# A change to a kernel

A Trainium2 kernel in raw Bass. Each change is traced through the code before it is run; then its result is given, and at the end why.

## The inputs

The reference program's inputs, by name, type and shape:

~~~text
L0_attn_x: float32 [16, 512, 128]
L0_attn_Wq: float32 [128, 128]
L0_attn_bq: float32 [128]
L0_attn_Wk: float32 [128, 128]
L0_attn_bk: float32 [128]
L0_attn_Wv: float32 [128, 128]
L0_attn_bv: float32 [128]
L0_attn_Wo: float32 [128, 128]
L0_attn_bo: float32 [128]
L0_attn_relative_k: float32 [255, 8]
L0_attn_relative_v: float32 [255, 8]
L0_ffn_router_w: float32 [128, 8]
L0_ffn_router_b: float32 [8]
L0_ffn_w1: float32 [8, 128, 256]
L0_ffn_b1: float32 [8, 256]
L0_ffn_w2: float32 [8, 256, 128]
L0_ffn_b2: float32 [8, 128]
L0_ffn_sw1: float32 [2, 128, 256]
L0_ffn_sb1: float32 [2, 256]
L0_ffn_sw2: float32 [2, 256, 128]
L0_ffn_sb2: float32 [2, 128]
~~~

## The kernel

This version passes the check below. Parts that the changes do not touch are left out, as marked.

~~~python
import math
from contextlib import ExitStack
import numpy as np
import concourse.bass as bass
from concourse import mybir
F32 = mybir.dt.float32
F16 = mybir.dt.float16
U32 = mybir.dt.uint32
U8 = mybir.dt.uint8
ALU = mybir.AluOpType
ACT = mybir.ActivationFunctionType
AX_X = mybir.AxisListType.X
P = 128
B, L, D = 16, 512, 128
H, DK = 16, 8
# ... lines 16 to 20 left out
PAIRS = B // 2
TOK = 2 * L
QT = 4
QUADS = 8
ROWS = QT * QUADS
STEPS = L // ROWS
RT = L // P
TILES = STEPS * QUADS
REL_K = 3 * QT * DK
RK_COLS = 2 * L - QT
RV_COLS = (L - ROWS) + L
# ... lines 32 to 34 left out
ROUNDS = 2
IN_ROUND = QUADS // ROUNDS
TR_BANKS = (0, 4, 5, 6)
PIECE_BANK = 1
# ... lines 39 to 41 left out
FAR = 2
FAR_COLS = (RT - FAR) * P
KEYS = L + FAR_COLS
START = 1
W_SCALE = 64.0
LOOK = 2
SLOTS = 4
# ... lines 49 to 59 stand in the diff
                  sw1, sw2, sb2, b1_cols, consts, rel_scratch, out):
    with ExitStack() as ctx:
        def sb(name, shape, dt=F32):
            return ctx.enter_context(nc.sbuf_tensor(name, shape, dt))
        def sem(name):
            return ctx.enter_context(nc.semaphore(name))
        ps = ctx.enter_context(nc.psum_tensor("ps", [P, 8, 512], F32))
        x_pair = sb("x_pair", [P, 8, D])
# ... lines 68 to 73 left out
        identh = sb("identh", [P, P], F16)
# ... lines 75 to 79 left out
        bq_row, bv_row, rv_last_row = (rows_s[:, i, :] for i in range(3))
# ... lines 81 to 86 left out
        w2_h, w2_l = (sb(n, [P, EXPERTS, 2, D], F16) for n in ("w2_h", "w2_l"))
        b1_s = sb("b1_s", [P, EXPERTS, 2])
# ... lines 89 to 95 stand in the diff
        rstd = sb("rstd", [P, 8])
        xn_t = sb("xn_t", [P, TOK])
        q_hi, q_lo = (sb(n, [P, TOK], F16) for n in ("q_hi", "q_lo"))
        k_lo = sb("k_lo", [P, 2, KEYS], F16)
        q_twice = sb("q_twice", [P, 2, TOK], F16)
        q_f = sb("q_f", [P, TOK])
# ... lines 102 to 105 left out
        v_s = sb("v_s", [P, 8, D])
        v_far = sb("v_far", [P, 2, RT - FAR, D])
        q_split = sb("q_split", [P, 2, H, 3, QT, DK], F16)
        q_rel = sb("q_rel", [REL_K, P, 4, DK], F16)
# ... lines 110 to 119 left out
        probs_t = [sb(f"probs_t{i}", [P, QUADS, RT, P]) for i in range(2)]
# ... lines 121 to 129 left out
        q_nat = x_pair[:].rearrange("p (b t) d -> p b (t d)", b=2)
# ... lines 131 to 151 left out
        loaded, w_loaded, ffn_loaded = sem("loaded"), sem("w_loaded"), sem("ffn_loaded")
        w_high, w_low = sem("w_high"), sem("w_low")
        setup_dve = sem("setup_dve")
        setup_pool = sem("setup_pool")
        x_landed, q_copies_landed, k_copies_landed = sem("x_landed"), sem("q_copies_landed"), sem("k_copies_landed")
        x_batch_landed = sem("x_batch_landed")
# ... lines 158 to 165 stand in the diff
        tr_done, evac_act, evac_dve = sem("tr_done"), sem("evac_act"), sem("evac_dve")
        av_done, rel_reduced, step_link = sem("av_done"), sem("rel_reduced"), sem("step_link")
        rel_tr, rel_t_ready = sem("rel_tr"), sem("rel_t_ready")
        rel_stored = (sem("rel_stored_even"), sem("rel_stored_odd"))
        rel_landed, rel_nat_tr, o_ready, wo_done = sem("rel_landed"), sem("rel_nat_tr"), sem("o_ready"), sem("wo_done")
        inv_t_done, pool_link = sem("inv_t_done"), sem("pool_link")
        spread_ready = sem("spread_ready")
        ffn_link, x1_var, x1_rstd = sem("ffn_link"), sem("x1_var"), sem("x1_rstd")
        hn_ready, hn_tr, h_ready = sem("hn_ready"), sem("hn_tr"), sem("h_ready")
        h_low, hid_high, hid_low = sem("h_low"), sem("hid_high"), sem("hid_low")
        gate_done, gap_ready, e_gap_ready, comb_ready = sem("gate_done"), sem("gap_ready"), sem("e_gap_ready"), sem("comb_ready")
        comb_tr, comb_t_ready, bias_done, bias_added = sem("comb_tr"), sem("comb_t_ready"), sem("bias_done"), sem("bias_added")
        up_done, gelu_done, down_done, y_used = sem("up_done"), sem("gelu_done"), sem("down_done"), sem("y_used")
        final_ready, stored = sem("final_ready"), sem("stored")
# ... lines 180 to 186 stand in the diff
        KEY_COPIES = 12
# ... lines 188 to 194 stand in the diff
        counted_back = (down_done, hid_low)
        block = ctx.enter_context(nc.Block())
        def bank_h(bank, n):
            return ps[:, bank, :].bitcast(F16)[:, 0:n]
        @block.sync
        def _(sp):
# ... lines 201 to 234 left out
            def store_rel(pair, row, s):
                sp.wait_ge(rel_t_ready, START + pair * STEPS + s + 1)
                for half in range(2):
                    cols = slice((2 * s + half) * P, (2 * s + half + 1) * P)
                    sp.dma_start(rel_scratch[bass.ds(row, 32), cols], rel_t[32 * half:32 * half + 32, s % 2, :]).then_inc(rel_stored[s % 2], 16)
            def copy_queries(pair, first):
                if not first:
                    sp.wait_ge(stat_ready, START + pair * STEPS * STAT_OPS - 1)
                sp.wait_ge(hi_ready, START + pair * 4 + 4)
# ... lines 244 to 256 stand in the diff
                    sp.dma_start(k_swap[parity][64 - 64 * half:128 - 64 * half, b, :], k_hi[parity][64 * half:64 * half + 64, b, :]).then_inc(k_copies_landed, 16)
            def pair_windows(pair, parity, first, ahead):
                row = sp.snap(sp.to_reg(pair * 32))
                if not first:
# ... lines 261 to 263 left out
                for s in range(STEPS):
                    if s:
                        value_window(pair, s - 1)
                    elif not first:
                        value_window(pair - 1, STEPS - 1)
                    if s >= 3:
# ... lines 270 to 288 stand in the diff
            rel_rows = rel_scratch.rearrange("(b h) (t p d) -> b t p h d", h=H, p=P, d=DK)
            batch_rows = x.rearrange("(n t p) d -> n p t d", t=TPB, p=P)
            def load_rel(b):
                sp.dma_start(x_batch, batch_rows[bass.ds(b, 1), :, :, :].rearrange("n p t d -> (n p) t d")).then_inc(x_batch_landed, 16)
                for t in range(TPB):
                    sp.dma_start(rel_nat[:, t, :, :], rel_rows[bass.ds(b, 1), t, :, :, :].rearrange("b p h d -> (b p) h d")).then_inc(rel_landed, 16)
# ... lines 295 to 326 left out
        def _(pool):
# ... lines 328 to 330 left out
            nc.gpsimd.memset(comb[:], 1.0 / NS / W_SCALE).then_inc(setup_pool, 1)
            pool.wait_ge(setup_pool, SETUP_POOL)
# ... lines 333 to 338 stand in the diff
                                        rows.unsqueeze(3).broadcast_to([P, 4, ROWS, DK]),
                                        mask8h[:].unsqueeze(1).unsqueeze(1).broadcast_to([P, 4, ROWS, DK]), ALU.mult).then_inc(stat_ready, 1)
# ... lines 341 to 354 left out
            def pair_steps(pair, first, ahead):
                pool.wait_ge(q_copies_landed, START + (pair + 1) * COPIES * 16)
                for s in range(STEPS):
                    if s >= 2 or not first:
                        pool.wait_ge(score_done, START + (pair * STEPS + s - 1) * QUADS)
                    spread_high(s)
                    spread_low(s)
# ... lines 362 to 371 stand in the diff
                pair_steps(2 * i + 2, False, True)
            pair_steps(PAIRS - 1, False, False)
            def deviations_after(b):
                pool.wait_ge(x1_var, START + b + 1)
                nc.gpsimd.tensor_tensor(rstd[:, 0:TPB], var_eps[:, 0:TPB], half_pow[:, 0:TPB], ALU.pow).then_inc(pool_link, 1)
# ... lines 377 to 401 left out
        def _(act):
            def rows_t(pair, half, bank):
# ... lines 404 to 410 stand in the diff
                plain = q_f[:, b * L:(b + 1) * L]
# ... lines 412 to 436 stand in the diff
                for i in range(IN_ROUND):
                    q = IN_ROUND * j + i
# ... lines 439 to 441 left out
            def score_round(pair, parity, s, j, first, ahead):
                exponentials(pair, parity, s, j, first)
                piece = piece_in(s, j, ahead)
                for b in range(2):
                    if piece == f"rows{b}":
                        rows_t(pair + 1, b, PIECE_BANK)
                    if piece == f"keys{b}":
                        plain_keys(pair + 1, b, PIECE_BANK)
                    if piece == f"queries{b}":
# ... lines 451 to 471 stand in the diff
                nc.scalar.activation(high[:], weights, ACT.Copy, scale=W_SCALE).then_inc(w_high, 1)
            def pair_steps(pair, parity, first, ahead):
                if not first:
# ... lines 475 to 478 left out
            def normalised(b, slot):
                act.wait_ge(x1_rstd, START + b + 1)
                for t in range(TPB):
                    last = nc.scalar.activation(x1[:, t, :], acc[:, slot, t, :], ACT.Identity, bias=shift[:, t:t + 1], scale=rstd[:, t:t + 1])
                last.then_inc(hn_ready, 1)
# ... lines 484 to 516 left out
            for b in range(2):
                queries(0, b, 4 + b)
                high_queries(0, b)
# ... lines 520 to 526 stand in the diff
            pair_steps(0, 0, True, True)
            for i in range(PAIRS // 2 - 1):
# ... lines 529 to 539 left out
        def _(dve):
            class Links:
                def __init__(self, semaphore, before):
                    self.semaphore, self.before, self.n = semaphore, before, 0
# ... lines 544 to 546 left out
                def wait(self):
                    dve.wait_ge(self.semaphore, START + self.before + self.n)
# ... lines 549 to 611 stand in the diff
                nc.vector.tensor_tensor(v_masked[:], ps[:, AV_BANK, 0:256].rearrange("p (c h) -> p c h", h=4),
                                        m4.unsqueeze(1).broadcast_to([P, 2 * ROWS, 4]), ALU.mult).then_inc(step_link, 1)
                nc.vector.tensor_tensor(r_masked[:], ps[:, AV_BANK, 256:512].rearrange("p (g l h) -> p g l h", l=QT, h=DK),
                                        m4.unsqueeze(1).unsqueeze(3).broadcast_to([P, 8, QT, DK]), ALU.mult).then_inc(step_link, 1)
            def reduce_values(pair, s):
                dve.wait_ge(step_link, START + (pair * STEPS + s) * STEP_LINKS + 1)
                for b in range(2):
                    nc.vector.tensor_reduce(attn_t[:, bass.ds(pair * TOK + b * L + s * ROWS, ROWS)],
                                            v_masked[:, b * ROWS:(b + 1) * ROWS, :], op=ALU.add, axis=AX_X)
            def reduce_relative(pair, s):
                dve.wait_ge(step_link, START + (pair * STEPS + s) * STEP_LINKS + 2)
                dve.wait_ge(rel_tr, START + pair * STEPS + s)
                nc.vector.tensor_reduce(rel_o[:, 0:2, :].rearrange("p a (g h) -> p (a g) h", h=DK), r_masked[:].rearrange("p g l h -> p g h l"),
                                        op=ALU.add, axis=AX_X).then_inc(rel_reduced, 1)
            def rel_out(pair, s):
                dve.wait_ge(rel_tr, START + pair * STEPS + s + 1)
                dve.wait_ge(rel_stored[s % 2], START + pair * STEPS * 16 + s // 2 * 32)
# ... lines 629 to 676 stand in the diff
                    nc.vector.tensor_tensor(spread_rows[b], head_rows[:, b, :].unsqueeze(1).unsqueeze(3).broadcast_to([P, QT, H, DK]),
                                            m4.unsqueeze(2).unsqueeze(3).broadcast_to([P, QT, H, DK]), ALU.mult).then_inc(spread_ready, 1)
            def reciprocals(pair, parity):
                dve.wait_ge(exp_done, START + (pair + 1) * TILES)
                nc.vector.reciprocal(inv_all[:, bass.ds(pair * STEPS * QUADS, STEPS * QUADS)], row_sum[parity][:]).then_inc(inv_done, 1)
# ... lines 682 to 690 stand in the diff
                reduce_values(pair, s - 1)
                rel_out(pair, s - 1)
# ... lines 693 to 799 left out
            def setup():
                dve.wait_ge(loaded, 16 * LOADS)
                nc.vector.tensor_copy(mask8h[:], const[:, M8:M8 + DK]).then_inc(setup_dve, 1)
                nc.vector.tensor_copy(mask4h[:], m4.unsqueeze(2).broadcast_to([P, QT, DK])).then_inc(setup_dve, 1)
                nc.vector.tensor_copy(identh[:], ident).then_inc(setup_dve, 1)
# ... lines 805 to 832 stand in the diff
            for i in range(PAIRS // 2 - 1):
# ... lines 834 to 836 left out
            nc.vector.tensor_scalar(b2_s[:], b2_s[:], W_SCALE, None, ALU.mult).then_inc(w_low, 1)
# ... lines 838 to 845 left out
        def _(pe):
# ... lines 847 to 849 left out
            def piece_read(pair, piece):
# ... lines 851 to 857 left out
                elif piece == "keys1":
                    pe.wait_ge(k_ready, START + ahead * 2 + 2)
                elif piece == "queries0":
                    pe.wait_ge(q_ready, START + ahead * 2 + 1)
                elif piece == "queries1":
                    pe.wait_ge(q_ready, START + ahead * 2 + 2)
                elif piece == "natural0":
# ... lines 865 to 878 stand in the diff
                if j == ROUNDS - 1:
                    pe.wait_ge(stat_ready, START + (pair * STEPS + s + 2) * STAT_OPS)
# ... lines 881 to 897 left out
            def project_keys(pair, b, bank):
                pe.wait_ge(xn_t_ready, START + pair * 2 + b + 1)
                nc.tensor.matmul(ps[:, bank, :], wk_s[:], xn_t[:, b * L:(b + 1) * L], start=True, stop=True).then_inc(proj_done, 1)
            def project_queries(pair, b, bank):
                nc.tensor.matmul(ps[:, bank, :], wq_s[:], xn_t[:, b * L:(b + 1) * L], start=True, stop=True).then_inc(proj_done, 1)
            def natural_queries(pair, b, bank):
                pe.wait_ge(q_ready, START + pair * 2 + b + 1)
# ... lines 905 to 918 stand in the diff
                                            start=True, stop=True)
                last.then_inc(proj_done, 1)
            def group_keys(rows, group):
                start = min(group, RT - FAR) * P
# ... lines 923 to 961 left out
                            relative_terms(s, q)
# ... lines 963 to 972 stand in the diff
                        else:
# ... lines 974 to 982 stand in the diff
                        elif not first:
                            evacuated(pair - 1, STEPS - 1, IN_ROUND + last_q)
                    for rt in range(RT):
                        if here and (q % IN_ROUND, rt) == (IN_ROUND - 1, RT - 1):
                            next_scores_wait(*here)
                        last = nc.tensor.transpose(ps[:, bank, rt * P:(rt + 1) * P], probs[:, q, rt * P:(rt + 1) * P], ident)
                    last.then_inc(tr_done, 1)
            def value_products(pair, s, b):
                group = s // GROUP_STEPS
                if b == 0:
                    evacuated(pair, s, QUADS - 3)
                    evacuated(pair, s, QUADS - 1)
                    pe.wait_ge(rel_reduced, START + pair * STEPS + s)
# ... lines 996 to 1002 stand in the diff
                        cols = probs_t[s % 2][:, :, rt, at:at + 32].rearrange("p q (l h) -> p q l h", l=QT)[:, :, :, (g % 2) * 4:(g % 2) * 4 + 4]
                        values = v_far[:, b, block - FAR, :] if far else v_s[:, b * 4 + block, :]
                        nc.tensor.matmul(ps[32 * g:32 * g + 32, AV_BANK, b * P:(b + 1) * P], values[:, 32 * g:32 * g + 32], cols,
                                         start=rt == 0, stop=rt == RT - 1, skip_group_check=True)
# ... lines 1007 to 1020 left out
            def score_round(pair, parity, s, j, first, ahead):
                scores(parity, s, j)
                trailing = s - 2 + j
# ... lines 1024 to 1032 left out
                for b in range(2):
                    if piece == f"values{b}":
                        project_values(pair, b, PIECE_BANK)
                    if piece == f"rows{b}":
                        rows_t(pair + 1, b, PIECE_BANK)
                    if piece == f"keys{b}":
                        project_keys(pair + 1, b, PIECE_BANK)
                    if piece == f"queries{b}":
# ... lines 1041 to 1059 stand in the diff
            def last_step(pair):
# ... lines 1061 to 1067 stand in the diff
                value_products(pair, s, 0)
                relative_products(pair, s, 0)
# ... lines 1070 to 1117 left out
            def up(b, slot, e):
                if e == 0:
                    pe.wait_ge(h_low, START + b + 1)
                for k in range(2):
                    pe.wait_ge(gelu_done, START + b * 20 + (e * 2 + k - 1 if e else 0))
                    cols = slice(k * P, (k + 1) * P)
# ... lines 1124 to 1163 left out
            pe.wait_ge(setup_dve, SETUP_DVE)
            for b in range(2):
                project_keys(0, b, 2 + b)
            for b in range(2):
# ... lines 1168 to 1176 stand in the diff
            nc.tensor.transpose(ps[:, TR_BANKS[1], 0:P], ident, ident)
            pair_steps(0, 0, True, True)
            for i in range(PAIRS // 2 - 1):
# ... lines 1180 to 1193 left out
def relative_windows(table_k, table_v):
# ... lines 1195 to 1198 left out
    rows, cols = np.arange(QT)[:, None], np.arange(RK_COLS)[None, :]
    keys = table_k[at(cols - (L - QT) - rows)]
    rk = np.ascontiguousarray(keys.transpose(0, 2, 1).reshape(QT * DK, RK_COLS))
    part, cols = np.arange(P)[:, None], np.arange(RV_COLS)[None, :]
# ... lines 1203 to 1241 left out
~~~

## The check

Each version is built for the chip and then run in the instruction-level simulator with its race detector on. The run must end, and the outputs must be finite and agree with the reference within bounds. A version can fail by a data race, a semaphore race, a deadlock, NaN or inf, wrong values, a read of memory that it has not written, or a refusal by the build. The simulator fills memory that was never written with NaN and refuses most reads of bytes that still belong to an earlier tile.

## Change 1, to the kernel above

~~~diff
--- before.py
+++ after.py
@@ -49,11 +49,12 @@
 M4, M16, IOTA, M8 = 0, 4, 20, 28
 IDENT = 36
 CONSTS = IDENT + P
-AHEAD = {(8, 0): "rows0", (8, 1): "rows1", (9, 0): "keys0", (9, 1): "keys1", (11, 0): "queries0", (11, 1): "queries1",
-         (12, 0): "natural0", (12, 1): "natural1", (14, 1): "relative0", (15, 0): "relative1"}
+AHEAD = {(8, 0): "rows0", (8, 1): "rows1", (9, 0): "keys0", (9, 1): "keys1", (11, 1): "queries0", (12, 0): "natural0",
+         (12, 1): "queries1", (13, 0): "natural1", (13, 1): "relative00", (14, 0): "relative01", (14, 1): "relative10",
+         (15, 0): "relative11"}
 OWN = {(0, 1): "values0", (1, 0): "values1"}
-def tr_bank(q, piece):
-    return TR_BANKS[3 if piece and piece.startswith("relative") and q % IN_ROUND == 0 else q % IN_ROUND]
+def tr_bank(q):
+    return TR_BANKS[q % IN_ROUND]
 def piece_in(s, j, ahead):
     return OWN.get((s, j)) or (AHEAD.get((s, j)) if ahead else None)
 def attention_ffn(nc, x, w_qkv, cols, rows, wo_t, bo, rk_win, rv_win, rw, rb, w1, w2, b2,
@@ -89,7 +90,7 @@
         b2_s = sb("b2_s", [EXPERTS, D])
         half_pow = sb("half_pow", [P, 8])
         e_const = sb("e_const", [P, TPB])
-        settled = sb("settled", [P, 1])
+        settled, settled_rows = sb("settled", [P, 1]), sb("settled_rows", [P, 4])
         stats = sb("stats", [P, 8, 6])
         mv = sb("mv", [P, 8, 2])
         var_eps = sb("var_eps", [P, 8])
@@ -158,8 +159,10 @@
         var_ready, rstd_ready, xn_ready, xn_tr = sem("var_ready"), sem("rstd_ready"), sem("xn_ready"), sem("xn_tr")
         xn_t_ready, proj_done, hi_ready = sem("xn_t_ready"), sem("proj_done"), sem("hi_ready")
         q_ready, k_ready, nat_ready = sem("q_ready"), sem("k_ready"), sem("nat_ready")
+        nat_tr, q_split_low, v_ready = sem("nat_tr"), sem("q_split_low"), sem("v_ready")
         dve_link, ln_link = sem("dve_link"), sem("ln_link")
-        operands_ready, q_split_ready, q_rel_tr = sem("operands_ready"), sem("q_split_ready"), sem("q_rel_tr")
+        k_low_ready, q_low_ready, v_far_ready = sem("k_low_ready"), sem("q_low_ready"), sem("v_far_ready")
+        q_split_ready, q_rel_tr = sem("q_split_ready"), sem("q_rel_tr")
         q_rel_ready = sem("q_rel_ready")
         stat_ready, rv_landed = sem("stat_ready"), sem("rv_landed")
         score_done, max_done, exp_done, inv_done = sem("score_done"), sem("max_done"), sem("exp_done"), sem("inv_done")
@@ -180,7 +183,7 @@
         LOADS = 5
         W_LOADS = 6
         FFN_LOADS = 7
-        SETUP_DVE = 10
+        SETUP_DVE = 9
         SETUP_POOL = 4
         STAT_OPS = 4
         COPIES = 8
@@ -188,7 +191,7 @@
         counted = (bias_added, h_low, hid_high, ln_link, q_copies_landed, k_copies_landed, x_batch_landed, av_done, bias_done, comb_ready, comb_t_ready, comb_tr, dve_link,
                    e_gap_ready, evac_act, evac_dve, exp_done, ffn_link, final_ready, gap_ready, gate_done,
                    gelu_done, h_ready, hi_ready, hn_ready, hn_tr, inv_done, max_done,
-                   o_ready, operands_ready, proj_done, q_ready, k_ready, nat_ready, q_rel_ready, q_rel_tr, q_split_ready, rel_reduced, rel_landed,
+                   o_ready, k_low_ready, q_low_ready, v_far_ready, proj_done, q_ready, k_ready, nat_ready, nat_tr, q_split_low, v_ready, q_rel_ready, q_rel_tr, q_split_ready, rel_reduced, rel_landed,
                    rel_nat_tr, *rel_stored, rel_t_ready, rel_tr, rstd_ready, rv_landed, score_done,
                    stat_ready, step_link, stored, tr_done, up_done, var_ready, pool_link, spread_ready, inv_t_done,
                    wo_done, x1_rstd, x1_var, xn_ready, xn_t_ready, xn_tr, y_used)
@@ -244,13 +247,13 @@
                 for half in range(2):
                     for copy in range(2):
                         sp.dma_start(q_twice[64 * copy:64 * copy + 64, half, :], q_hi[64 * half:64 * half + 64, :]).then_inc(q_copies_landed, 16)
-                sp.wait_ge(operands_ready, START + pair * 6 + 4)
+                sp.wait_ge(q_low_ready, START + pair * 2 + 2)
                 for odd in range(2):
                     for half in range(2):
                         at = 64 * (half ^ odd)
                         sp.dma_start(q_lo_pair[at:at + 64, odd, :], q_lo[64 * half:64 * half + 64, :]).then_inc(q_copies_landed, 16)
             def copy_keys(pair, parity, b):
-                sp.wait_ge(operands_ready, START + pair * 6 + b + 1)
+                sp.wait_ge(k_low_ready, START + pair * 2 + b + 1)
                 for half in range(2):
                     for piece, source in enumerate((k_hi[parity], k_lo)):
                         sp.dma_start(k_both[parity][64 * piece:64 * piece + 64, half, b, :], source[64 * half:64 * half + 64, b, :]).then_inc(k_copies_landed, 16)
@@ -270,19 +273,18 @@
                         store_rel(pair, row, s - 3)
                     elif not first:
                         store_rel(pair - 1, row_before, STEPS + s - 3)
-                    if ahead and s == 11:
-                        for b in range(2):
-                            copy_keys(pair + 1, 1 - parity, b)
+                    if ahead and s in (11, 12):
+                        copy_keys(pair + 1, 1 - parity, s - 11)
                     if ahead and s == STEPS - 2:
                         copy_queries(pair + 1, False)
                     if not ahead and s == 2:
                         first_rel()
             def next_rows(pair):
                 following = sp.snap(sp.to_reg(pair + 1))
-                sp.wait_ge(q_split_ready, START + pair * 4 + 4)
+                sp.wait_ge(q_split_low, START + pair * 2 + 2)
                 sp.dma_start(x_pair[:], x_rows[bass.ds(following, 1), :, :, :].rearrange("n p t d -> (n p) t d")).then_inc(x_landed, 16)
             def first_rel():
-                sp.wait_ge(q_split_ready, START + PAIRS * 4)
+                sp.wait_ge(q_split_low, START + PAIRS * 2)
                 for half in rel_stored:
                     sp.wait_ge(half, START + (PAIRS - 1) * STEPS * 16)
                 load_rel(0)
@@ -333,6 +335,23 @@
             def deviations(pair):
                 pool.wait_ge(var_ready, START + pair + 1)
                 nc.gpsimd.tensor_tensor(rstd[:], var_eps[:], half_pow[:], ALU.pow).then_inc(rstd_ready, 1)
+            def normalised(pair):
+                pool.wait_ge(rstd_ready, START + pair + 1)
+                for t in range(8):
+                    nc.gpsimd.tensor_scalar(x_pair[:, t, :], x_pair[:, t, :], mv[:, t, 0:1], rstd[:, t:t + 1],
+                                            ALU.subtract, ALU.mult).then_inc(xn_ready, 1)
+            def low_queries(pair, b):
+                pool.wait_ge(hi_ready, START + pair * 4 + 2 + b + 1)
+                cols = slice(b * L, (b + 1) * L)
+                nc.gpsimd.tensor_tensor(q_lo[:, cols], q_f[:, cols], q_hi[:, cols], ALU.subtract).then_inc(q_low_ready, 1)
+            def split_low(pair, b):
+                pool.wait_ge(q_split_ready, START + pair * 2 + b + 1)
+                natural = q_nat[:, b, :].rearrange("p (l h d) -> p h l d", l=QT, d=DK)
+                nc.gpsimd.tensor_tensor(q_split[:, b, :, 2, :, :], natural, q_split[:, b, :, 0, :, :], ALU.subtract).then_inc(q_split_low, 1)
+            def far_values(pair, b):
+                pool.wait_ge(v_ready, START + pair * 2 + b + 1)
+                nc.gpsimd.tensor_tensor(v_far[:, b, :, :], v_s[:, b * RT + FAR:b * RT + RT, :],
+                                        rv_last_row[:].unsqueeze(1).broadcast_to([P, RT - FAR, D]), ALU.add).then_inc(v_far_ready, 1)
             def spread_high(s):
                 rows = q_twice[:].rearrange("p a (b c) -> p (a b) c", b=2)[:, :, s * ROWS:(s + 1) * ROWS]
                 nc.gpsimd.tensor_tensor(stat_hi[s % 2][:].rearrange("p a b q (l h) -> p (a b) (q l) h", h=DK),
@@ -362,10 +381,25 @@
                     if s == 0:
                         pool.wait_ge(q_rel_ready, START + pair * 4 + 4)
                     spread_relative(s)
-                    if ahead and s == 7:
+                    if s == 2:
+                        for b in range(2):
+                            far_values(pair, b)
+                    if ahead and s == 8:
                         deviations(pair + 1)
+                        normalised(pair + 1)
+                    if ahead and s == 14:
+                        split_low(pair + 1, 0)
+                    if ahead and s == 15:
+                        for b in range(2):
+                            low_queries(pair + 1, b)
+                        split_low(pair + 1, 1)
             deviations(0)
+            normalised(0)
             pool.wait_ge(setup_dve, SETUP_DVE)
+            for b in range(2):
+                low_queries(0, b)
+            for b in range(2):
+                split_low(0, b)
             pair_steps(0, True, True)
             for i in range(PAIRS // 2 - 1):
                 pair_steps(2 * i + 1, False, True)
@@ -404,7 +438,7 @@
                 act.wait_ge(xn_tr, START + pair * 2 + half + 1)
                 nc.scalar.activation(xn_t[:, half * L:(half + 1) * L], ps[:, bank, :], ACT.Copy).then_inc(xn_t_ready, 1)
             def plain_keys(pair, b, bank):
-                act.wait_ge(proj_done, START + pair * 8 + b + 1)
+                act.wait_ge(proj_done, START + pair * 6 + b + 1)
                 nc.scalar.activation(q_f[:, b * L:(b + 1) * L], ps[:, bank, :], ACT.Copy).then_inc(k_ready, 1)
             def high_keys(pair, parity, b):
                 act.wait_ge(k_ready, START + pair * 2 + b + 1)
@@ -412,25 +446,25 @@
                 nc.scalar.activation(k_hi[parity][:, b, FAR_COLS:KEYS], plain, ACT.Identity, bias=bks_col[:, 0:1])
                 nc.scalar.activation(k_hi[parity][:, b, 0:FAR_COLS], plain[:, FAR * P:L], ACT.Identity, bias=bk_far_col[:, 0:1]).then_inc(hi_ready, 1)
             def natural_queries(pair, b, bank):
-                act.wait_ge(proj_done, START + pair * 8 + 4 + b + 1)
+                act.wait_ge(nat_tr, START + pair * 2 + b + 1)
                 nc.scalar.activation(q_nat[:, b, :], ps[:, bank, :], ACT.Copy).then_inc(nat_ready, 1)
             def queries(pair, b, bank):
-                act.wait_ge(operands_ready, START + pair * 6 + b + 1)
-                act.wait_ge(proj_done, START + pair * 8 + 2 + b + 1)
+                act.wait_ge(k_low_ready, START + pair * 2 + b + 1)
+                act.wait_ge(proj_done, START + pair * 6 + 2 + b + 1)
                 nc.scalar.activation(q_f[:, b * L:(b + 1) * L], ps[:, bank, :], ACT.Identity, bias=bq_col[:, 0:1]).then_inc(q_ready, 1)
             def high_queries(pair, b):
                 act.wait_ge(q_ready, START + pair * 2 + b + 1)
                 nc.scalar.activation(q_hi[:, b * L:(b + 1) * L], q_f[:, b * L:(b + 1) * L], ACT.Copy).then_inc(hi_ready, 1)
-            def relative_queries(pair, b, bank, first):
+            def relative_queries(pair, b, half, bank, first):
                 if not first:
                     act.wait_ge(stat_ready, START + pair * STEPS * STAT_OPS)
-                act.wait_ge(q_rel_tr, START + pair * 4 + b * 2 + 1)
-                nc.scalar.activation(q_rel[:, :, b * 2, :], bank_h(bank, 8 * P)[0:REL_K, :].rearrange("k (h q) -> k q h", h=DK),
+                act.wait_ge(q_rel_tr, START + pair * 4 + b * 2 + half + 1)
+                nc.scalar.activation(q_rel[:, :, b * 2 + half, :], bank_h(bank, 8 * P)[0:REL_K, :].rearrange("k (h q) -> k q h", h=DK),
                                      ACT.Copy).then_inc(q_rel_ready, 1)
-            def evacuate(pair, s, j, piece):
+            def evacuate(pair, s, j):
                 for q in (IN_ROUND * j + 2, IN_ROUND * j + 3):
                     act.wait_ge(tr_done, START + pair * TILES + s * QUADS + q + 1)
-                    nc.scalar.activation(probs_t[s % 2][:, q, :, :].rearrange("p r c -> p (r c)"), ps[:, tr_bank(q, piece), :], ACT.Copy).then_inc(evac_act, 1)
+                    nc.scalar.activation(probs_t[s % 2][:, q, :, :].rearrange("p r c -> p (r c)"), ps[:, tr_bank(q), :], ACT.Copy).then_inc(evac_act, 1)
             def exponentials(pair, parity, s, j, first):
                 if s or not first:
                     act.wait_ge(tr_done, START + pair * TILES + (s - 1) * QUADS + IN_ROUND * (j + 1))
@@ -451,21 +485,22 @@
                         queries(pair + 1, b, PIECE_BANK)
                     if piece == f"natural{b}":
                         natural_queries(pair + 1, b, PIECE_BANK)
-                    if piece == f"relative{b}":
-                        relative_queries(pair + 1, b, 0, False)
+                    for half in range(2):
+                        if piece == f"relative{b}{half}":
+                            relative_queries(pair + 1, b, half, PIECE_BANK, False)
                 if j == 1:
-                    evacuate(pair, s, 0, piece)
+                    evacuate(pair, s, 0)
                 elif s:
-                    evacuate(pair, s - 1, 1, piece)
+                    evacuate(pair, s - 1, 1)
                 elif not first:
-                    evacuate(pair - 1, STEPS - 1, 1, piece)
+                    evacuate(pair - 1, STEPS - 1, 1)
                 if ahead and s == 10:
                     high_keys(pair + 1, 1 - parity, j)
-                if ahead and s == 13:
-                    high_queries(pair + 1, j)
+                if ahead and j == 1 and s in (12, 13):
+                    high_queries(pair + 1, s - 12)
             def last_step(pair):
                 s = STEPS - 1
-                evacuate(pair, s, 1, None)
+                evacuate(pair, s, 1)
                 normalised(0, 0)
                 prepare_h(0, 0)
             def high_weights(high, weights):
@@ -520,7 +555,7 @@
             for b in range(2):
                 natural_queries(0, b, 6 + b)
             for b in range(2):
-                relative_queries(0, b, 2 * b, True)
+                relative_queries(0, b, 0, 2 * b, True)
             act.wait_ge(w_loaded, 16 * W_LOADS)
             high_weights(w1_h, w1_s)
             high_weights(w2_h, w2_s)
@@ -549,63 +584,48 @@
                 def settle(self):
                     self.wait()
                     nc.vector.memset(settled[:], 0.0)
-            LN_LINKS, SPLIT_LINKS = 9, 2
-            def statistics(pair, half):
-                if half == 0:
+            LN_LINKS = 16
+            def statistics(pair, n):
+                if n == 0:
                     dve.wait_ge(x_landed, START + (pair + 1) * 16)
-                for t in range(half * 4, half * 4 + 4):
+                for t in (2 * n, 2 * n + 1):
                     nc.vector.bn_stats(stats[:, t, :], x_pair[:, t, :]).then_inc(ln_link, 1)
+            def aggregates(pair, n):
+                dve.wait_ge(ln_link, START + pair * LN_LINKS + (2, 4, 8, 12)[n])
+                nc.vector.memset(settled_rows[:, n:n + 1], 0.0)
+                for t in (2 * n, 2 * n + 1):
+                    nc.vector.bn_aggr(mv[:, t, :], stats[:, t, :]).then_inc(ln_link, 1)
             def variances(pair):
-                dve.wait_ge(ln_link, START + pair * LN_LINKS + 8)
-                nc.vector.memset(settled[:], 0.0)
-                for t in range(8):
-                    last = nc.vector.bn_aggr(mv[:, t, :], stats[:, t, :])
-                last.then_inc(ln_link, 1)
-                dve.wait_ge(ln_link, START + pair * LN_LINKS + 9)
+                dve.wait_ge(ln_link, START + (pair + 1) * LN_LINKS)
                 nc.vector.tensor_scalar(var_eps[:], mv[:, :, 1], LN_EPS, None, ALU.add).then_inc(var_ready, 1)
-            def normalised(pair, half):
-                dve.wait_ge(rstd_ready, START + pair + 1)
-                for t in range(half * 4, half * 4 + 4):
-                    nc.vector.tensor_scalar(x_pair[:, t, :], x_pair[:, t, :], mv[:, t, 0:1], rstd[:, t:t + 1],
-                                            ALU.subtract, ALU.mult).then_inc(xn_ready, 1)
             def low_keys(pair, parity, b):
                 dve.wait_ge(hi_ready, START + pair * 4 + b + 1)
                 plain = q_f[:, b * L:(b + 1) * L]
                 nc.vector.scalar_tensor_tensor(k_lo[:, b, FAR_COLS:KEYS], plain, bks_col[:, 0:1], k_hi[parity][:, b, FAR_COLS:KEYS], ALU.add, ALU.subtract)
                 nc.vector.scalar_tensor_tensor(k_lo[:, b, 0:FAR_COLS], plain[:, FAR * P:L], bk_far_col[:, 0:1], k_hi[parity][:, b, 0:FAR_COLS],
-                                               ALU.add, ALU.subtract).then_inc(operands_ready, 1)
-            def low_queries(pair, b):
-                dve.wait_ge(hi_ready, START + pair * 4 + 2 + b + 1)
-                cols = slice(b * L, (b + 1) * L)
-                nc.vector.tensor_tensor(q_lo[:, cols], q_f[:, cols], q_hi[:, cols], ALU.subtract).then_inc(operands_ready, 1)
+                                               ALU.add, ALU.subtract).then_inc(k_low_ready, 1)
             def split_queries(pair, b):
                 dve.wait_ge(nat_ready, START + pair * 2 + b + 1)
                 natural = q_nat[:, b, :].rearrange("p (l h d) -> p h l d", l=QT, d=DK)
                 nc.vector.tensor_copy(q_split[:, b, :, 0, :, :], natural).then_inc(dve_link, 1)
-                dve.wait_ge(dve_link, START + pair * SPLIT_LINKS + b + 1)
+                dve.wait_ge(dve_link, START + pair * 2 + b + 1)
                 nc.vector.tensor_copy(q_split[:, b, :, 1, :, :], q_split[:, b, :, 0, :, :]).then_inc(q_split_ready, 1)
-                nc.vector.tensor_tensor(q_split[:, b, :, 2, :, :], natural, q_split[:, b, :, 0, :, :],
-                                        ALU.subtract).then_inc(q_split_ready, 1)
-            def relative_queries(pair, b, bank, first):
-                if not first:
-                    dve.wait_ge(stat_ready, START + pair * STEPS * STAT_OPS)
-                dve.wait_ge(q_rel_tr, START + pair * 4 + b * 2 + 2)
+            def first_relative_queries(b, bank):
+                dve.wait_ge(q_rel_tr, START + b * 2 + 2)
                 nc.vector.tensor_copy(q_rel[:, :, b * 2 + 1, :],
-                                      bank_h(bank + 1, 8 * P)[0:REL_K, :].rearrange("k (h q) -> k q h", h=DK)).then_inc(q_rel_ready, 1)
+                                      bank_h(bank, 8 * P)[0:REL_K, :].rearrange("k (h q) -> k q h", h=DK)).then_inc(q_rel_ready, 1)
             def values(pair, b, bank):
-                dve.wait_ge(proj_done, START + pair * 8 + 7 + b)
+                dve.wait_ge(proj_done, START + pair * 6 + 5 + b)
                 nc.vector.tensor_tensor(v_s[:, b * 4:b * 4 + 4, :], ps[:, bank, :].rearrange("p (t c) -> p t c", t=RT),
-                                        bv_row[:].unsqueeze(1).broadcast_to([P, RT, D]), ALU.add)
-                nc.vector.tensor_tensor(v_far[:, b, :, :], ps[:, bank, FAR * P:L].rearrange("p (t c) -> p t c", t=RT - FAR),
-                                        rv_last_row[:].unsqueeze(1).broadcast_to([P, RT - FAR, D]), ALU.add).then_inc(operands_ready, 1)
+                                        bv_row[:].unsqueeze(1).broadcast_to([P, RT, D]), ALU.add).then_inc(v_ready, 1)
             def maxima(pair, s, j):
                 for i in range(IN_ROUND):
                     q = IN_ROUND * j + i
                     dve.wait_ge(score_done, START + pair * TILES + s * QUADS + q + 1)
                     nc.vector.tensor_reduce(neg_max[:, q:q + 1], ps[:, i, :], op=ALU.max, axis=AX_X, negate=True).then_inc(max_done, 1)
-            def evacuate(pair, s, q, piece):
+            def evacuate(pair, s, q):
                 dve.wait_ge(tr_done, START + pair * TILES + s * QUADS + q + 1)
-                nc.vector.tensor_copy(probs_t[s % 2][:, q, :, :].rearrange("p r c -> p (r c)"), ps[:, tr_bank(q, piece), :]).then_inc(evac_dve, 1)
+                nc.vector.tensor_copy(probs_t[s % 2][:, q, :, :].rearrange("p r c -> p (r c)"), ps[:, tr_bank(q), :]).then_inc(evac_dve, 1)
             STEP_LINKS = 2
             def mask_products(pair, s):
                 dve.wait_ge(av_done, START + pair * STEPS + s + 1)
@@ -629,48 +649,45 @@
                 nc.vector.tensor_copy(rel_t[:, s % 2, :], ps[0:64, AV_BANK, 3 * P:4 * P]).then_inc(rel_t_ready, 1)
             def score_round(pair, parity, s, j, first, ahead):
                 maxima(pair, s, j)
+                trailing = (pair, s - 2) if s >= 2 else (pair - 1, STEPS + s - 2)
+                products = s >= 2 or not first
+                if ahead and (s, j) in ((11, 0), (12, 0)):
+                    low_keys(pair + 1, 1 - parity, s - 11)
+                if ahead and (s, j) in ((13, 0), (14, 0)):
+                    split_queries(pair + 1, s - 13)
+                if j == 1 and products:
+                    reduce_values(*trailing)
                 piece = piece_in(s, j, ahead)
                 for b in range(2):
                     if piece == f"values{b}":
                         values(pair, b, PIECE_BANK)
-                    if piece == f"relative{b}":
-                        relative_queries(pair + 1, b, 0, False)
-                trailing = (pair, s - 2) if s >= 2 else (pair - 1, STEPS + s - 2)
-                products = s >= 2 or not first
                 if j == 0:
                     before = (pair, s - 1) if s else (pair - 1, STEPS - 1)
                     transposed = s or not first
                     if transposed:
-                        evacuate(*before, IN_ROUND, piece)
+                        evacuate(*before, IN_ROUND)
                     if products:
                         mask_products(*trailing)
                     if transposed:
-                        evacuate(*before, IN_ROUND + 1, piece)
+                        evacuate(*before, IN_ROUND + 1)
                     if products:
                         reduce_relative(*trailing)
                 else:
                     if products:
-                        reduce_values(*trailing)
                         rel_out(*trailing)
-                    evacuate(pair, s, 0, piece)
-                    evacuate(pair, s, 1, piece)
+                    evacuate(pair, s, 0)
+                    evacuate(pair, s, 1)
                 if (s, j) == (0, 1) and not first:
                     reciprocals(pair - 1, 1 - parity)
                 if not ahead and (s, j) == (8, 1):
                     spread_heads()
-                if ahead:
-                    if j == 1 and s in (4, 5):
-                        statistics(pair + 1, s - 4)
-                    if (s, j) == (6, 0):
+                if ahead and j == 1:
+                    if 2 <= s <= 5:
+                        statistics(pair + 1, s - 2)
+                    if 3 <= s <= 6:
+                        aggregates(pair + 1, s - 3)
+                    if s == 6:
                         variances(pair + 1)
-                    if s == 7:
-                        normalised(pair + 1, j)
-                    if (s, j) in ((10, 1), (11, 0)):
-                        low_keys(pair + 1, 1 - parity, s - 10)
-                    if (s, j) in ((12, 1), (13, 0)):
-                        split_queries(pair + 1, s - 12)
-                    if (s, j) in ((13, 1), (14, 0)):
-                        low_queries(pair + 1, s - 13)
             def spread_heads():
                 dve.wait_ge(q_copies_landed, START + PAIRS * COPIES * 16)
                 for b in range(2):
@@ -682,9 +699,9 @@
             def last_step(pair, parity):
                 s = STEPS - 1
                 link = Links(ffn_link, 0)
-                evacuate(pair, s, IN_ROUND, None)
+                evacuate(pair, s, IN_ROUND)
                 mask_products(pair, s - 1)
-                evacuate(pair, s, IN_ROUND + 1, None)
+                evacuate(pair, s, IN_ROUND + 1)
                 reduce_relative(pair, s - 1)
                 reciprocals(pair, parity)
                 prepare_attention(0, link)
@@ -805,28 +822,26 @@
                 nc.vector.tensor_copy(rk_split[:], rk3).then_inc(setup_dve, 1)
                 nc.vector.tensor_scalar(wk_s[:], wk_s[:], SCALE, None, ALU.mult).then_inc(setup_dve, 1)
                 nc.vector.tensor_scalar(bks_col[:], bk_col[:], SCALE, None, ALU.mult).then_inc(setup_dve, 1)
-                nc.vector.tensor_tensor(rv_last_row[:], rv_last_row[:], bv_row[:], ALU.add).then_inc(setup_dve, 1)
                 nc.vector.tensor_reduce(head_rows[:].rearrange("p b (a h) -> p (b a) h", a=2),
                                         ident.rearrange("p (c l h) -> p c h l", l=QT, h=DK), op=ALU.add, axis=AX_X).then_inc(setup_dve, 1)
-                dve.wait_ge(setup_dve, 8)
+                dve.wait_ge(setup_dve, 7)
                 nc.vector.tensor_tensor(bk_far_col[:], bks_col[:], rk_last_col[:], ALU.add).then_inc(setup_dve, 1)
                 nc.vector.tensor_tensor(rk_split[32:64, :], rk3[32:64, :], rk_split[32:64, :], ALU.subtract).then_inc(setup_dve, 1)
                 dve.wait_ge(setup_dve, SETUP_DVE)
                 dve.wait_ge(setup_pool, SETUP_POOL)
-            statistics(0, 0)
-            statistics(0, 1)
+            for n in range(4):
+                statistics(0, n)
+                if n:
+                    aggregates(0, n - 1)
+            aggregates(0, 3)
             variances(0)
-            normalised(0, 0)
-            normalised(0, 1)
             setup()
             for b in range(2):
                 low_keys(0, 0, b)
             for b in range(2):
-                low_queries(0, b)
-            for b in range(2):
                 split_queries(0, b)
             for b in range(2):
-                relative_queries(0, b, 2 * b, True)
+                first_relative_queries(b, 2 * b + 1)
             low_weights(0, w1_s, w1_h, w1_l)
             low_weights(1, w2_s, w2_h, w2_l)
             pair_steps(0, 0, True, True)
@@ -865,14 +880,12 @@
                     pe.wait_ge(nat_ready, START + ahead * 2 + 1)
                 elif piece == "natural1":
                     pe.wait_ge(nat_ready, START + ahead * 2 + 2)
-                elif piece == "relative0":
-                    pe.wait_ge(q_rel_ready, START + ahead * 4 + 2)
-                elif piece == "relative1":
-                    pe.wait_ge(q_rel_ready, START + ahead * 4 + 4)
+                elif piece in ("relative00", "relative01", "relative10", "relative11"):
+                    pe.wait_ge(q_rel_ready, START + ahead * 4 + 2 * int(piece[-2]) + int(piece[-1]) + 1)
                 elif piece == "values0":
-                    pe.wait_ge(operands_ready, START + pair * 6 + 5)
+                    pe.wait_ge(v_ready, START + pair * 2 + 1)
                 elif piece == "values1":
-                    pe.wait_ge(operands_ready, START + pair * 6 + 6)
+                    pe.wait_ge(v_ready, START + pair * 2 + 2)
             def next_scores_wait(pair, s, j, first, ahead):
                 if (s, j) == (STEPS - 1, ROUNDS - 1) and not ahead:
                     return
@@ -905,14 +918,14 @@
                 for l in range(QT):
                     rows = q_f[:, b * L:(b + 1) * L].rearrange("p (q l) -> p l q", l=QT)[:, l, :]
                     last = nc.tensor.transpose(ps[:, bank, l * D:(l + 1) * D], rows, ident)
-                last.then_inc(proj_done, 1)
-            def relative_queries(pair, b, bank):
-                pe.wait_ge(q_split_ready, START + pair * 4 + b * 2 + 2)
-                for half in range(2):
-                    for h in range(8):
-                        pieces = q_split[:, b, half * 8 + h, :, :, :].rearrange("p a l d -> p (a l d)")
-                        last = nc.tensor.transpose(bank_h(bank + half, 8 * P)[0:REL_K, h * P:(h + 1) * P], pieces, identh[:])
-                    last.then_inc(q_rel_tr, 1)
+                last.then_inc(nat_tr, 1)
+            def relative_queries(pair, b, half, bank):
+                pe.wait_ge(q_split_ready, START + pair * 2 + b + 1)
+                pe.wait_ge(q_split_low, START + pair * 2 + b + 1)
+                for h in range(8):
+                    pieces = q_split[:, b, half * 8 + h, :, :, :].rearrange("p a l d -> p (a l d)")
+                    last = nc.tensor.transpose(bank_h(bank, 8 * P)[0:REL_K, h * P:(h + 1) * P], pieces, identh[:])
+                last.then_inc(q_rel_tr, 1)
             def project_values(pair, b, bank):
                 for t in range(RT):
                     last = nc.tensor.matmul(ps[:, bank, t * D:(t + 1) * D], xn_t[:, b * L + t * P:b * L + (t + 1) * P], wv_s[:],
@@ -963,10 +976,10 @@
             def evacuated(pair, s, q):
                 done = ((pair * STEPS + s) * ROUNDS + q // IN_ROUND) * 2 + q % 2 + 1
                 pe.wait_ge(evac_dve if q % IN_ROUND < 2 else evac_act, START + done)
-            def transposes(pair, s, j, first, piece, here=None):
+            def transposes(pair, s, j, first, here=None):
                 pe.wait_ge(exp_done, START + pair * TILES + s * QUADS + IN_ROUND * (j + 1))
                 for q in range(IN_ROUND * j, IN_ROUND * (j + 1)):
-                    bank = tr_bank(q, piece)
+                    bank = tr_bank(q)
                     if bank == TR_BANKS[0]:
                         if here:
                             round_read(*here[0:3], 1)
@@ -974,9 +987,7 @@
                             evacuated(pair, s, 0)
                     else:
                         last_q = TR_BANKS.index(bank)
-                        if q % IN_ROUND == 3 and tr_bank(0, piece) == bank:
-                            evacuated(pair, s, IN_ROUND * j)
-                        elif j:
+                        if j:
                             evacuated(pair, s, last_q)
                         elif s:
                             evacuated(pair, s - 1, IN_ROUND + last_q)
@@ -996,7 +1007,7 @@
                 else:
                     pe.wait_ge(rel_t_ready, START + pair * STEPS + s)
                 if s == 0:
-                    pe.wait_ge(operands_ready, START + pair * 6 + 5 + b)
+                    pe.wait_ge(v_far_ready, START + pair * 2 + b + 1)
                 for rt, (block, far) in enumerate(group_blocks(group)):
                     for g in range(4):
                         at = b * 64 + (g // 2) * 32
@@ -1041,19 +1052,20 @@
                         project_queries(pair + 1, b, PIECE_BANK)
                     if piece == f"natural{b}":
                         natural_queries(pair + 1, b, PIECE_BANK)
-                    if piece == f"relative{b}":
-                        relative_queries(pair + 1, b, 0)
+                    for half in range(2):
+                        if piece == f"relative{b}{half}":
+                            relative_queries(pair + 1, b, half, PIECE_BANK)
                 here = (pair, s, j, first, ahead)
                 if j == 1:
                     if s >= 2:
                         rel_transposes(pair, s - 2)
                     elif not first:
                         rel_transposes(pair - 1, STEPS + s - 2)
-                    transposes(pair, s, 0, first, piece, here)
+                    transposes(pair, s, 0, first, here)
                 elif s:
-                    transposes(pair, s - 1, 1, False, piece, here)
+                    transposes(pair, s - 1, 1, False, here)
                 elif not first:
-                    transposes(pair - 1, STEPS - 1, 1, False, piece, here)
+                    transposes(pair - 1, STEPS - 1, 1, False, here)
                 else:
                     next_scores_wait(*here)
                     nc.tensor.transpose(ps[:, TR_BANKS[1], 0:P], ident, ident)
@@ -1061,7 +1073,7 @@
                 s = STEPS - 1
                 value_products(pair, s - 1, 1)
                 relative_products(pair, s - 1, 1)
-                transposes(pair, s, 1, False, None)
+                transposes(pair, s, 1, False)
                 pe.wait_ge(spread_ready, START + 2)
                 evacuated(pair, s, IN_ROUND)
                 prepare_attention(0, 0, 0)
@@ -1168,9 +1180,11 @@
                 project_queries(0, b, 4 + b)
             for b in range(2):
                 natural_queries(0, b, 6 + b)
-            relative_queries(0, 0, 0)
+            for half in range(2):
+                relative_queries(0, 0, half, half)
             pe.wait_ge(k_ready, START + 2)
-            relative_queries(0, 1, 2)
+            for half in range(2):
+                relative_queries(0, 1, half, 2 + half)
             pe.wait_ge(q_rel_ready, START + 4)
             pe.wait_ge(k_copies_landed, START + KEY_COPIES * 16)
             pe.wait_ge(stat_ready, START + STAT_OPS)
~~~

### Trace

1. Hunks in diff order.
- `AHEAD` re-times the pieces and splits each relative piece in two; `tr_bank` always gives banks 0, 4, 5, 6.
- `settled_rows` [P,4] is added, 16 bytes per partition.
- `operands_ready` becomes `k_low_ready`, `q_low_ready`, `v_far_ready`; `nat_tr`, `q_split_low`, `v_ready` are new; all are in `counted`.
- `SETUP_DVE` goes 10 to 9.
- SP waits are renamed; `copy_keys` spreads over s=11 and 12.
- Pool takes over normalisation, low queries, the low split and `v_far`.
- ACT: `proj_done` stride 8 to 6, natural queries wait `nat_tr`, relative pieces use bank 1.
- DVE: statistics in four parts with `aggregates`; one `rv_last_row` add is removed; `low_keys` and `split_queries` move.
- PE: matching waits, and bank-6 handling is removed.

2. Setup count. One incrementing operation, the `rv_last_row` add, is removed. The inner wait goes 8 to 7, and two operations follow, giving 9. Does `v_far` lose the bias? It is now `v_s + rv_last_row`, and `v_s` already holds `bv_row`. The value is projection + bias + last row, as before. Pool reads `rv_last_row` after `setup_dve` 9, which follows DVE's wait on `loaded`.

3. `ln_link`, in DVE order: stats0 gives 1-2, stats1 3-4, aggr0 5-6, stats2 7-8, aggr1 9-10, stats3 11-12, aggr2 13-14, aggr3 15-16. The thresholds (2, 4, 8, 12) are exactly the last counts of stats0 to stats3. `variances` waits for `(pair + 1) * LN_LINKS`, 16 for pair 0. The prologue loop gives the same order. The Trainium skill's VectorE page says that DRAIN does not protect a same-engine read after write; here a semaphore wait stands in each such place.

4. Normalisation on Pool. `deviations` waits `var_ready`, and `normalised` waits `rstd_ready` before reading `rstd`, with `mv` ordered by `var_ready`. Both pointer scalars are fp32, the operands are in SBUF, and `xn_ready` still counts 8 per pair. In a middle pair DVE finishes variances at (6,1); Pool runs s=8 once scores of steps 0-6 are done, and emits spreads(8) first. PE needs `rows0` at (8,0). Spreads(9) follow normalisation and are needed only at the end of (8,1). No loop of waits forms. Overwriting `mv` from (3,1) of the next pair follows Pool's reads through `xn_ready`, PE, and scores.

5. `proj_done` per pair: keys 1, 2; queries 3, 4; values 5, 6. PE now issues queries0, natural0, queries1, natural1, and natural no longer counts here. ACT waits `pair * 6 + 2 + b + 1`, DVE `pair * 6 + 5 + b`. They agree. `nat_tr` counts 1, 2.

6. `q_f` reuse. Can `queries(pair+1, 0)` at (11,1) overwrite keys still being read? It waits `k_low_ready` b+1, raised by `low_keys` at DVE (11,0). Batch 1 is (12,0) before (12,1). `high_keys` ran on ACT at s=10. `high_queries` runs at (12,1) and (13,1), each after `q_ready`, so `hi_ready` counts 3 and 4 keep their meaning. Natural transposes at (12,0) and (13,0) wait for their own `q_ready`.

7. SP order. At s=12 `copy_keys` for batch 1 blocks until DVE (12,0). `rel_out` of step 11 at (13,1) needs odd stores through step 9, and `store_rel(..., s - 3)` with s=12 comes before that block. At s=14 `copy_queries` blocks for Pool's `low_queries` at s=15; `store_rel` 11 is already issued, enough for `rel_out` 13 at (15,1). The remaining stores follow once Pool advances, which step 8 tests.

8. The tight cycle candidate is (13,1). PE's `relative00` waits `q_split_ready` 1 and `q_split_low` 1. The first comes from DVE (13,0), after `nat_ready` 1 from ACT (12,0). The second comes from Pool s=14, which needs scores only through step 12. ACT then waits in `relative_queries` for `stat_ready` at the full 64 of the current pair, that is spreads(15). Pool s=15 needs `score_done` through step 13; PE issued `scores(13,1)` before the piece, so this can be met. Pool then needs `hi_ready` 4 for `low_queries` 1, from ACT (13,1) after the relative piece; that piece needs only the spreads, issued earlier in Pool's s=15. There is no cycle.

9. `relative10` at (14,1) waits for `split_low` 1 on Pool s=15, which waits for DVE (14,0). That split needs `nat_ready` 2 from ACT (13,0), and the scores of (14,0) are already issued. Spreads(15) precede it, so scores(15) are not starved. ACT's four writes to `q_rel` are in order 1 to 4, and `2 * int(piece[-2]) + int(piece[-1]) + 1` gives 1, 2, 3, 4. One half is 8·128 fp16 = 2048 bytes, exactly one bank.

10. Does bank 0 collide with transposes now? Relative pieces no longer use bank 0, so `tr_bank(q)` meets the ordinary condition: `round_read(*here[0:3], 1)` before q=0. Banks 4-6 wait for their last evacuation; the removed branch only served q=0 in bank 6. `scores`, and the wait before a piece in bank 1, are in left-out lines. `piece_read` covers the new names.

11. `q_nat` aliases `x_pair`. Pool's `split_low` waits `q_split_ready`, after both DVE copies. PE waits both semaphores. The next row DMA waits `q_split_low` pair·2+2, which covers DVE's reads transitively. DVE's earlier statistics at (2,1) still wait `x_landed`. The call place of `next_rows` is left out.

12. `v_far`. PE (1,1) starts `value_products(pair, 0, 0)` and waits `v_far_ready` 1. Pool makes it at s=2, needing scores of step 0 and `v_ready` 1 from DVE (0,1); batch 1 needs DVE (1,0). Both precede PE's stall. Could Pool overwrite old values? The previous pair's step 15 batch 0 is read at PE (0,1), batch 1 at (1,0), by the pattern `trailing = s - 2 + j`; the projection follows in the same round, and `proj_done` leads to `v_ready` and then Pool. The PE wait also covers `v_s`, since Pool saw `v_ready`.

13. Prologue. Pool waits `setup_dve` before `low_queries(0)`; DVE's setup waits only for Pool's four setup operations, issued before `deviations(0)`. ACT's queries wait for DVE's `low_keys`, which waits ACT's high keys. PE uses banks 0, 1 then 2, 3; ACT reads 0 and 2, DVE 1 and 3, waiting `q_rel_tr` 1, 3 and 2, 4. PE waits `k_ready` 2 before reusing banks 2 and 3.

14. Moving `reduce_values` forward in j=1 is harmless: its `step_link` count was raised in `mask_products` at j=0. The last pair's `first_rel` waits `q_split_low` PAIRS·2 = 16, which is reached.

15. No fault is found. The riskiest new access is Pool's `v_far` write against PE's previous reads, closed by `pool.wait_ge(v_ready, START + pair * 2 + b + 1)`. The riskiest wait is ACT's full `stat_ready` at (13,1), met because spreads(15) precede `low_queries`. The remaining doubt sits in left-out lines, so the forecast is a pass.

Verdict before the run: it passes the check (chance of passing: 82 in 100).

### Result

The version passed the check. It also gave the right result on a Trainium2 chip.

## Why change 1 passed

A near version failed with a semaphore race:

~~~text
SemaphoreRace: Pool (I-2300) increments semaphore 126:operands_ready from 3 to 4 and is not ordered after Activation (I-3569)'s wait for it >= 3, which can be met by DVE (I-7758) (incremented it to 3) and also by this update: on hardware the wait may pass after either.
~~~

From that version to this one (the hunks that bear on the fault; 5 others are left out):

~~~diff
--- before.py
+++ after.py
@@ -162,5 +162,6 @@
         nat_tr, q_split_low, v_ready = sem("nat_tr"), sem("q_split_low"), sem("v_ready")
         dve_link, ln_link = sem("dve_link"), sem("ln_link")
-        operands_ready, q_split_ready, q_rel_tr = sem("operands_ready"), sem("q_split_ready"), sem("q_rel_tr")
+        k_low_ready, q_low_ready, v_far_ready = sem("k_low_ready"), sem("q_low_ready"), sem("v_far_ready")
+        q_split_ready, q_rel_tr = sem("q_split_ready"), sem("q_rel_tr")
         q_rel_ready = sem("q_rel_ready")
         stat_ready, rv_landed = sem("stat_ready"), sem("rv_landed")
@@ -343,5 +344,5 @@
                 pool.wait_ge(hi_ready, START + pair * 4 + 2 + b + 1)
                 cols = slice(b * L, (b + 1) * L)
-                nc.gpsimd.tensor_tensor(q_lo[:, cols], q_f[:, cols], q_hi[:, cols], ALU.subtract).then_inc(operands_ready, 1)
+                nc.gpsimd.tensor_tensor(q_lo[:, cols], q_f[:, cols], q_hi[:, cols], ALU.subtract).then_inc(q_low_ready, 1)
             def split_low(pair, b):
                 pool.wait_ge(q_split_ready, START + pair * 2 + b + 1)
@@ -449,5 +450,5 @@
                 nc.scalar.activation(q_nat[:, b, :], ps[:, bank, :], ACT.Copy).then_inc(nat_ready, 1)
             def queries(pair, b, bank):
-                act.wait_ge(operands_ready, START + pair * 6 + b + 1)
+                act.wait_ge(k_low_ready, START + pair * 2 + b + 1)
                 act.wait_ge(proj_done, START + pair * 6 + 2 + b + 1)
                 nc.scalar.activation(q_f[:, b * L:(b + 1) * L], ps[:, bank, :], ACT.Identity, bias=bq_col[:, 0:1]).then_inc(q_ready, 1)
@@ -603,5 +604,5 @@
                 nc.vector.scalar_tensor_tensor(k_lo[:, b, FAR_COLS:KEYS], plain, bks_col[:, 0:1], k_hi[parity][:, b, FAR_COLS:KEYS], ALU.add, ALU.subtract)
                 nc.vector.scalar_tensor_tensor(k_lo[:, b, 0:FAR_COLS], plain[:, FAR * P:L], bk_far_col[:, 0:1], k_hi[parity][:, b, 0:FAR_COLS],
-                                               ALU.add, ALU.subtract).then_inc(operands_ready, 1)
+                                               ALU.add, ALU.subtract).then_inc(k_low_ready, 1)
             def split_queries(pair, b):
                 dve.wait_ge(nat_ready, START + pair * 2 + b + 1)
~~~

Three producers' counts are at issue. `low_keys` runs on DVE; `low_queries` and `far_values` now run on Pool. In the near version all three raised `operands_ready`. Starting from `START = 1`, `low_keys(0, 0, 0)` gives 2 and `low_keys(0, 0, 1)` gives 3. ACT's `queries(0, 1, ...)` waits for `START + 0 + 1 + 1` = 3.

Pool's `low_queries(0, 0)` needs `hi_ready` 4, reached by `high_queries(0, 0)`, which ACT issues before that wait. Nothing orders this Pool increment after the second `low_keys`, so it could supply the 3 itself. ACT could then overwrite `q_f` for batch 1 while DVE still reads it. The message names this shape: Pool's 3 to 4, DVE's increment to 3, Activation's wait for >= 3. The matching to these calls is likely, from the values.

This version waits `act.wait_ge(k_low_ready, START + pair * 2 + b + 1)`, and apart from SP's `START` only `low_keys` on DVE raises that semaphore; apart from it, `q_low_ready` and `v_far_ready` are raised only by Pool. In the kernel before the change, apart from SP's `START` every `operands_ready` increment was on DVE, whose program order fixed which one gave each count. The deciding rule comes from the message: a wait must not be one that another, unordered update can meet. The version also gave the right result on the chip.

The trace in hindsight. Steps 5, 6 and 8 to 13 followed the waits that mattered; step 6 came closest, tying `k_low_ready` to `low_keys`. No step asked whether one engine alone raises each new semaphore, which is what the near version got wrong.

Step 8, "that piece needs only the spreads", is false: `relative_queries` also waits `q_rel_tr`. The acyclic result stands, since its first PE transposes need Pool's s=14 split.

Step 13, "DVE's setup waits only for Pool's four setup operations", is false: it also waits `loaded` and its own `setup_dve` (7, then 9).

Step 12 inferred the batch order of `value_products` per round, whose calls stand in left-out lines; steps 10 and 11 noted left-out lines as well. The passing result settles those doubts for this version.

To carry over. When part of the work behind one counting semaphore moves to another engine, check each wait on it: every increment that the wait does not count must be ordered after the wait or after the increments that it counts, or the count split into one semaphore per producing engine.
